# A change to a kernel

A Trainium2 kernel in raw Bass. Each change is traced through the code before it is run; then its result is given, and at the end why.

## The inputs

From the reference program:

~~~python
kernel_name = 'mk_adaln_ffn_d1_seqx_r2_e0f863'
~~~

The reference program's inputs, by name, type and shape:

~~~text
x: float32 [16, 512, 512]
itok_B_0_2: int32 [16]
L0_cond_W1: float32 [512, 128]
L0_cond_b1: float32 [128]
L0_cond_v: float32 [128]
L0_ffn_ln_gamma: float32 [512]
L0_ffn_ln_beta: float32 [512]
L0_ffn_fc1_q: int32 [512, 2048]
L0_ffn_fc1_scales: float32 [4, 2048]
L0_ffn_fc1_bias: float32 [2048]
L0_ffn_fc2_q: int32 [2048, 512]
L0_ffn_fc2_scales: float32 [16, 512]
L0_ffn_fc2_bias: float32 [512]
~~~

## The kernel

This version passes the check below.

~~~python
from contextlib import ExitStack
import concourse.bass as bass
from concourse import mybir
ALU = mybir.AluOpType
ACT = mybir.ActivationFunctionType
AX_X = mybir.AxisListType.X
F32 = mybir.dt.float32
F32R = mybir.dt.float32r
I32 = mybir.dt.int32
P = 128
Q = 32
NEG = -1e30
EPS = 1e-5
def build(nc, x, itok, cond_w, cond_b, cond_v, gamma, beta, fc1_q, fc1_s, fc1_b, fc2_q, fc2_s, fc2_b, out):
    B, S, D = x.shape
    F = fc1_q.shape[1]
    NJ = S // P
    ND = D // P
    NF = F // P
    NG = NF // ND
    assert tuple(cond_w.shape) == (D, P)
    assert S == 512 and D == 512 and NJ == 4 and ND == 4 and NF == 16 and B % 2 == 0
    SLOT = 544
    POOL_CONSTS = 7
    A_STEPS = 50
    with ExitStack() as ctx:
        def sb(name, shape, dt=F32):
            return ctx.enter_context(nc.sbuf_tensor(name, shape, dt))
        def sem(name):
            return ctx.enter_context(nc.semaphore(name))
        with ExitStack() as raw:
            q1, s1, q2, s2 = (raw.enter_context(nc.sbuf_tensor(name, shape, dt)) for name, shape, dt in (
                ("fc1_codes", [P, ND, F], I32), ("fc1_scaled", [P, ND, F], F32),
                ("fc2_codes", [P, NF, D], I32), ("fc2_scaled", [P, NF, D], F32)))
        w1_hi = sb("w1_hi", [P, ND, F], F32R)
        w1_lo = sb("w1_lo", [P, ND, F], F32R)
        w2_hi = sb("w2_hi", [P, NF, D], F32R)
        w2_lo = sb("w2_lo", [P, NF, D], F32R)
        wc_hi = sb("wc_hi", [P, ND, P], F32R)
        wc_lo = sb("wc_lo", [P, ND, P], F32R)
        hT_hi = sb("hT_hi", [P, ND, S], F32R)
        hT_lo = sb("hT_lo", [P, ND, S], F32R)
        xt = [sb(f"x{p}", [P, NJ, D]) for p in range(2)]
        scratch = sb("scratch", [P, NJ * SLOT])
        xs_hi = [sb(f"xs_hi{i}", [P, D], F32R) for i in range(2)]
        xs_lo = [sb(f"xs_lo{i}", [P, D], F32R) for i in range(2)]
        with ExitStack() as shared:
            h_f = [shared.enter_context(nc.sbuf_tensor(f"h_f{i}", [P, S], F32)) for i in range(2)]
        part_hi = sb("part_hi", [P, S], F32R)
        part_lo = sb("part_lo", [P, S], F32R)
        coef = sb("coef", [P, S], F32R)
        u_rows = sb("u_rows", [P, D], F32R)
        e_all = sb("e_all", [P, NJ, Q])
        y_f = [sb(f"y_f{i}", [P, S]) for i in range(2)]
        y_hi = [sb(f"y_hi{i}", [P, S], F32R) for i in range(2)]
        y_lo = [sb(f"y_lo{i}", [P, S], F32R) for i in range(2)]
        b2h = sb("b2h", [P, D])
        ident = sb("ident", [P, P])
        v_bc = sb("v_bc", [P, P])
        sgn = sb("sgn", [P, P])
        u_sums = sb("u_sums", [P, Q])
        ident_q = sb("ident_q", [P, Q])
        row_kind = sb("row_kind", [P, 4])
        sgn_blk = sb("sgn_blk", [P, NJ])
        pen_sel = sb("pen_sel", [P, NJ])
        pen_own = sb("pen_own", [P, NJ])
        ones = sb("ones", [P, Q])
        b1c = sb("b1c", [P, 1])
        v_col = sb("v_col", [P, 1])
        gam = sb("gam", [P, ND])
        bet = sb("bet", [P, ND])
        b1 = sb("b1", [P, NF])
        tok_i = sb("tok_i", [P, B], I32)
        tok = sb("tok", [P, B])
        is0 = sb("is0", [P, B])
        is1 = sb("is1", [P, B])
        row_i = sb("row_i", [P, NJ], I32)
        blk_i = sb("blk_i", [P, NJ], I32)
        blk_d = sb("blk_d", [P, NJ])
        part_i = sb("part_i", [P, 2], I32)
        part_f = sb("part_f", [P, 2])
        row_f = sb("row_f", [P, NJ])
        row_a = sb("row_a", [P, NJ])
        row_b = sb("row_b", [P, NJ])
        par = sb("par", [P, B, 8])
        cur = sb("cur", [P, 8])
        pen_p = sb("pen_p", [P, P])
        columns4 = sb("columns4", [P, 12 * NJ])
        taken = iter(range(12))
        def small():
            k = next(taken)
            return columns4[:, k * NJ:(k + 1) * NJ]
        pen_c = small()
        blk_max = small()
        s_col = small()
        e_arg = small()
        m_sel = small()
        m_col = sb("m_col", [P, 1])
        dcnt = small()
        c_row = small()
        stats = sb("stats", [P, NJ, 6])
        mv = sb("mv", [P, NJ, 2])
        ve = small()
        nt = small()
        rs_i = small()
        rstd = [small() for _ in range(2)]
        th = scratch[:, 0:S]
        sc_row = scratch[:, SLOT:SLOT + S]
        fwd = scratch[:, 2 * SLOT:2 * SLOT + S + 1]
        bwd = scratch[:, 3 * SLOT:3 * SLOT + S + 1]
        p_f = scratch[:, 2 * SLOT:2 * SLOT + S]
        c_f = scratch[:, 3 * SLOT:3 * SLOT + S]
        pooled = [scratch[:, J * SLOT:J * SLOT + D] for J in range(NJ)]
        wc_f = scratch[:, SLOT:SLOT + ND * P]
        def by_block(ap):
            return ap.rearrange("p (j n) -> p j n", j=NJ)
        def f32(ap):
            return ap.bitcast(F32)
        def bank(name):
            return ctx.enter_context(nc.psum_tensor(name, [P, 512], F32))
        z_ps = [bank(f"z_ps{r}") for r in range(NJ)]
        y_ps = [bank(f"y_ps{i}") for i in range(2)]
        a_ps = [bank(f"a_ps{i}") for i in range(2)]
        wc_in = sem("wc_in")
        cond_in = sem("cond_in")
        v_ready = sem("v_ready")
        const_in = sem("const_in")
        tok_in = sem("tok_in")
        bias_in = sem("bias_in")
        x_in = [[sem(f"x_in{p}_{J}") for J in range(NJ)] for p in range(2)]
        stored = [sem(f"stored{J}") for J in range(NJ)]
        pool_const = sem("pool_const")
        dve_const = sem("dve_const")
        dve_step = sem("dve_step")
        cond_ready = sem("cond_ready")
        w_in = [sem(f"w_in{g}") for g in range(2 * ND)]
        w_unit = [sem(f"w_unit{g}") for g in range(2 * ND)]
        xt_tr = sem("xt_tr")
        xt_hi = sem("xt_hi")
        xt_ready = sem("xt_ready")
        at_done = sem("at_done")
        tanh_done = sem("tanh_done")
        sc_mm = sem("sc_mm")
        sc_ready = sem("sc_ready")
        args_ready = sem("args_ready")
        exp_done = sem("exp_done")
        pc_ready = sem("pc_ready")
        xs_ready = sem("xs_ready")
        xs_used = sem("xs_used")
        usum_done = sem("usum_done")
        usum_ready = sem("usum_ready")
        dsum_done = sem("dsum_done")
        c_ready = sem("c_ready")
        u_done = sem("u_done")
        u_hi = sem("u_hi")
        u_ready = sem("u_ready")
        pz_done = sem("pz_done")
        pooled_done = sem("pooled_done")
        res_added = sem("res_added")
        bias_added = sem("bias_added")
        h_ready = sem("h_ready")
        h_tr = sem("h_tr")
        h_affine = sem("h_affine")
        hT_hi_done = sem("hT_hi_done")
        hT_done = sem("hT_done")
        fc1_done = sem("fc1_done")
        silu_done = sem("silu_done")
        yhi_done = sem("yhi_done")
        split_done = sem("split_done")
        fc2_done = sem("fc2_done")
        final_done = sem("final_done")
        last_rows = sem("last_rows")
        LAST = 2 * NF - 4
        PE_PLAN = {3: [("T", 0)], 4: [("AT", 0), ("T", 1)], 5: [("AT", 1), ("T", 2)], 6: [("AT", 2), ("T", 3)],
                   7: [("AT", 3)], 8: [("SC", 0)], 14: [("USUM", 0), ("U", 0)], 16: [("DSUM", 0)],
                   18: [("PZ", 0)], 19: [("PZ", 1)], 20: [("PZ", 2)], 21: [("PZ", 3)]}
        ACT_PLAN = {3: [("XT", 0)], 4: [("XT", 1)], 5: [("XT", 2)], 6: [("XT", 3)], 7: [("TANH", 0)],
                    8: [("SC", 0)], 12: [("EXP", 0)], 14: [("U", 0)], 18: [("PZ", 0)], 19: [("PZ", 1)],
                    20: [("PZ", 2)], 21: [("PZ", 3)]}
        DVE_PLAN = {3: [("XT", 0)], 4: [("XT", 1)], 5: [("XT", 2)], 6: [("XT", 3)], 7: [("PAR", 0)],
                    8: [("SCAN", 0)], 9: [("COLS", 0)], 10: [("ROWMAX", 0)], 11: [("ARGS", 0)], 12: [("XS", 0)],
                    13: [("PC", 0)], 14: [("USUM", 0)], 15: [("U", 0), ("XS", 1)], 16: [("DSUM", 0)],
                    18: [("LN", 0), ("XS", 2)], 19: [("LN", 1), ("XS", 3)], 20: [("LN", 2)], 21: [("LN", 3)],
                    22: [("RSTD", 0)], 23: [("H", 0)]}
        PE_FIRST = [("AT", 0), ("AT", 1), ("AT", 2), ("AT", 3), ("SC", 0), ("USUM", 0), ("U", 0), ("DSUM", 0),
                    ("PZ", 0), ("PZ", 1), ("PZ", 2), ("PZ", 3)]
        ACT_FIRST = [("XT", 0), ("XT", 1), ("XT", 2), ("XT", 3), ("TANH", 0), ("SC", 0), ("W", 0), ("EXP", 0), ("U", 0),
                     ("PZ", 0), ("PZ", 1), ("PZ", 2), ("W", ND), ("PZ", 3)]
        DVE_FIRST = [("XT", 0), ("XT", 1), ("XT", 2), ("XT", 3), ("PAR", 0), ("D", 0), ("SCAN", 0), ("COLS", 0),
                     ("ROWMAX", 0), ("ARGS", 0), ("XS", 0), ("XS", 1), ("USUM", 0), ("PC", 0), ("U", 0), ("DSUM", 0),
                     ("XS", 2), ("XS", 3), ("L", 0), ("LN", 0), ("D", ND), ("LN", 1), ("LN", 2), ("LN", 3),
                     ("RSTD", 0), ("H", 0), ("L", ND)]
        DVE_LATE = {0: [("D", 1)], 1: [("D", 5)], 2: [("L", 1)], 3: [("D", 2), ("L", 5)], 4: [("D", 6)], 5: [("L", 2)],
                    6: [("L", 6)], 15: [("D", 3)], 16: [("D", 7)], 17: [("L", 3)], 19: [("L", 7)]}
        ACT_LATE = {1: [1], 2: [5], 4: [2], 5: [6], 16: [3], 17: [7]}
        def is_first(a):
            return isinstance(a, int) and a == 0
        def is_last(b):
            return isinstance(b, int) and b == B - 1
        def xs_buffers(a, n):
            return (hT_hi[:, n, :], hT_lo[:, n, :]) if is_first(a) else (xs_hi[n % 2][:], xs_lo[n % 2][:])
        def xt_buffers(a, s):
            if is_first(a):
                return z_ps[s][:], hT_hi[:, s, :], hT_lo[:, s, :]
            return a_ps[0][:], part_hi[:], part_lo[:]
        def w_views(g):
            part = slice((g % ND) * NG, (g % ND + 1) * NG)
            if g < ND:
                cols = slice(part.start * P, part.stop * P)
                return tuple(t[:, :, cols] for t in (q1, s1, w1_hi, w1_lo))
            return tuple(t[:, part, :] for t in (q2, s2, w2_hi, w2_lo))
        block = ctx.enter_context(nc.Block())
        @block.sync
        def _(sp):
            x_dram = x.rearrange("b (j p) d -> (b j) p d", p=P)
            out_dram = out.rearrange("b (j p) d -> (b j) p d", p=P)
            def load_x(a, p):
                for J in range(NJ):
                    sp.dma_start(xt[p][:, J, :], x_dram[bass.ds(a * NJ + J, 1), :, :].rearrange("a p d -> p (a d)")).then_inc(x_in[p][J], 16)
            def store(b, p, J):
                sp.wait_ge(final_done, b * NJ + (J + 1))
                sp.dma_start(out_dram[bass.ds(b * NJ + J, 1), :, :].rearrange("a p d -> p (a d)"), xt[p][:, J, :]).then_inc(stored[J], 16)
            def load_w1(g):
                cols = slice(g * NG * P, (g + 1) * NG * P)
                sp.dma_start(q1[:, :, cols], fc1_q[:, cols].rearrange("(c p) f -> p c f", p=P)).then_inc(w_in[g], 16)
                sp.dma_start(s1[:, :, cols], fc1_s[:, cols].rearrange("(o k) f -> o k f", o=1).to_broadcast([P, ND, NG * P])).then_inc(w_in[g], 16)
            def load_w2(g):
                rows = slice(g * NG, (g + 1) * NG)
                sp.dma_start(q2[:, rows, :], fc2_q[g * NG * P:(g + 1) * NG * P, :].rearrange("(k p) d -> p k d", p=P)).then_inc(w_in[ND + g], 16)
                sp.dma_start(s2[:, rows, :], fc2_s[rows, :].rearrange("(o k) d -> o k d", o=1).to_broadcast([P, NG, D])).then_inc(w_in[ND + g], 16)
            load_x(0, 0)
            load_w1(0)
            load_w2(0)
            sp.dma_start(gam[:], gamma.rearrange("(c p) -> p c", p=P), allow_slow_non_contiguous=True).then_inc(const_in, 16)
            sp.dma_start(bet[:], beta.rearrange("(c p) -> p c", p=P), allow_slow_non_contiguous=True).then_inc(const_in, 16)
            sp.dma_start(b1[:], fc1_b.rearrange("(c p) -> p c", p=P), allow_slow_non_contiguous=True).then_inc(const_in, 16)
            sp.dma_start(b2h[:], fc2_b.rearrange("(o d) -> o d", o=1).to_broadcast([P, D])).then_inc(bias_in, 16)
            load_w1(1)
            load_w2(1)
            load_x(1, 1)
            for g in range(2, ND):
                load_w1(g)
                load_w2(g)
            def turn(b, p):
                for J in range(NJ):
                    store(b - 1, p, J)
                for J in range(NJ):
                    sp.wait_ge(stored[J], b * 16)
                    sp.dma_start(xt[p][:, J, :], x_dram[bass.ds((b + 1) * NJ + J, 1), :, :].rearrange("a p d -> p (a d)")).then_inc(x_in[p][J], 16)
            with sp.Fori(0, B // 2 - 1) as i:
                turn(i * 2 + 1, 0)
                turn(i * 2 + 2, 1)
            for b in (B - 2, B - 1):
                for J in range(NJ):
                    store(b, b % 2, J)
            for J in range(NJ):
                sp.wait_ge(stored[J], 16 * B)
        @block.gpsimd
        def _(pool):
            done = [0]
            def link(ins):
                done[0] += 1
                ins.then_inc(pool_const, 1)
                pool.wait_ge(pool_const, done[0])
            link(nc.gpsimd.iota(row_i[:], pattern=[[P, NJ]], base=0, channel_multiplier=1))
            link(nc.gpsimd.iota(blk_i[:], pattern=[[1, NJ]], base=0, channel_multiplier=0))
            link(nc.gpsimd.memset(ident[:], 0.0))
            link(nc.gpsimd.affine_select(out=ident[:], in_=ident[:], compare_op=ALU.not_equal, fill=1.0, base=0,
                                         pattern=[[-1, P]], channel_multiplier=1))
            link(nc.gpsimd.memset(sgn[:], 0.0))
            link(nc.gpsimd.affine_select(out=sgn[:], in_=sgn[:], compare_op=ALU.is_ge, fill=1.0, base=0,
                                         pattern=[[-1, P]], channel_multiplier=1))
            link(nc.gpsimd.affine_select(out=sgn[:], in_=sgn[:], compare_op=ALU.is_ge, fill=-1.0, base=0,
                                         pattern=[[1, P]], channel_multiplier=-1))
            assert done[0] == POOL_CONSTS
            def residual(a, p, J):
                pool.wait_ge(pooled_done, a * NJ + (J + 1))
                nc.gpsimd.tensor_tensor(xt[p][:, J, :], xt[p][:, J, :], pooled[J], ALU.add).then_inc(res_added, 1)
            def bias(a, p, J):
                pool.wait_ge(res_added, a * NJ + (J + 1))
                if J == 0:
                    pool.wait_ge(h_ready, a * NJ + NJ)
                nc.gpsimd.tensor_tensor(xt[p][:, J, :], xt[p][:, J, :], b2h[:], ALU.add).then_inc(bias_added, 1)
            def stage_a(a, p):
                for J in range(NJ):
                    residual(a, p, J)
                for J in range(NJ):
                    bias(a, p, J)
            pool.wait_ge(bias_in, 16)
            link(nc.gpsimd.tensor_scalar(b2h[:], b2h[:], 0.5, None, ALU.mult))
            stage_a(0, 0)
            with pool.Fori(0, B // 2 - 1) as i:
                stage_a(i * 2 + 1, 1)
                stage_a(i * 2 + 2, 0)
            stage_a(B - 1, 1)
        @block.scalar
        def _(act):
            act.dma_start(wc_f.rearrange("p (c a) -> p c a", c=ND), cond_w.rearrange("(c p) a -> p c a", p=P)).then_inc(wc_in, 16)
            act.dma_start(tok_i[:], itok.rearrange("(o d) -> o d", o=1).to_broadcast([P, B])).then_inc(tok_in, 16)
            act.dma_start(v_col[:], cond_v.rearrange("(p o) -> p o", o=1)).then_inc(cond_in, 16)
            act.dma_start(b1c[:], cond_b.rearrange("(p o) -> p o", o=1)).then_inc(cond_in, 16)
            def copy(o, i):
                return nc.scalar.activation(o, i, ACT.Copy)
            def xt_hi_part(a, s):
                act.wait_ge(xt_tr, a * NJ + (s + 1))
                if s >= 1 and not is_first(a):
                    act.wait_ge(at_done, a * NJ + s)
                bank, hi, _ = xt_buffers(a, s)
                copy(hi, bank).then_inc(xt_hi, 1)
            def tanh(a, _):
                if is_first(a):
                    act.wait_ge(cond_in, 16 * 2)
                act.wait_ge(at_done, a * NJ + NJ)
                nc.scalar.activation(th, a_ps[1][:], ACT.Tanh, bias=b1c[:, 0:1]).then_inc(tanh_done, 1)
            def scores(a, _):
                act.wait_ge(sc_mm, a + 1)
                copy(sc_row, a_ps[0][:]).then_inc(sc_ready, 1)
            def exps(a, _):
                act.wait_ge(args_ready, a + 1)
                nc.scalar.activation(e_all[:, :, 0:3], e_arg[:].rearrange("p (j o) -> p j o", o=1).to_broadcast([P, NJ, 3]),
                                     ACT.Exp).then_inc(exp_done, 1)
                nc.scalar.activation(c_f, c_f, ACT.Exp, bias=m_col[:, 0:1]).then_inc(exp_done, 1)
                for J in range(NJ):
                    blk = p_f[:, J * P:(J + 1) * P]
                    nc.scalar.activation(blk, blk, ACT.Exp, bias=s_col[:, J:J + 1]).then_inc(exp_done, 1)
            def u_hi_part(a, _):
                act.wait_ge(u_done, a + 1)
                copy(u_rows[:], a_ps[0][:]).then_inc(u_hi, 1)
            def pool_rows(a, J):
                if J == 0:
                    act.wait_ge(c_ready, a + 1)
                act.wait_ge(pz_done, a * NJ + (J + 1))
                nc.scalar.activation(pooled[J], a_ps[J % 2][:], ACT.Copy, scale=c_row[:, J:J + 1]).then_inc(pooled_done, 1)
            def h_scaled(a, c):
                act.wait_ge(h_tr, a * ND + (c + 1))
                if c >= 2:
                    act.wait_ge(hT_done, a * ND + (c - 1))
                nc.scalar.activation(h_f[c % 2][:], a_ps[c % 2][:], ACT.Identity, bias=bet[:, c:c + 1],
                                     scale=gam[:, c:c + 1]).then_inc(h_affine, 1)
            steps = {"XT": xt_hi_part, "TANH": tanh, "SC": scores, "EXP": exps, "U": u_hi_part, "PZ": pool_rows}
            def silu(b, k):
                act.wait_ge(fc1_done, b * NF + (k + 1))
                if k >= 2 or not is_first(b):
                    act.wait_ge(split_done, b * NF + (k - 1))
                nc.scalar.activation(y_f[k % 2][:], y_ps[k % 2][:], ACT.Silu, bias=b1[:, k:k + 1]).then_inc(silu_done, 1)
            def w_hi_part(g):
                _, wf, hi, _ = w_views(g)
                act.wait_ge(w_unit[g], 1)
                nc.scalar.activation(hi, wf, ACT.Copy, scale=1.0 if g < ND else 0.5).then_inc(w_unit[g], 1)
            def ffn(b, with_a, first=False):
                for k in range(2):
                    silu(b, k)
                for h in range(LAST):
                    if h % 2 == 0:
                        silu(b, h // 2 + 2)
                    if first:
                        for g in ACT_LATE.get(h, []):
                            w_hi_part(g)
                    if with_a:
                        for name, n in ACT_PLAN.get(h, []):
                            steps[name](b + 1, n)
                if with_a:
                    for c in range(ND):
                        h_scaled(b + 1, c)
            for name, n in ACT_FIRST:
                if name == "W":
                    w_hi_part(n)
                else:
                    steps[name](0, n)
            act.wait_ge(const_in, 16 * 3)
            for c in range(ND):
                h_scaled(0, c)
            ffn(0, True, True)
            ffn(1, True)
            with act.Fori(1, B // 2 - 1) as i:
                ffn(i * 2, True)
                ffn(i * 2 + 1, True)
            ffn(B - 2, True)
            ffn(B - 1, False)
        @block.vector
        def _(dve):
            v = nc.vector
            done = [0]
            def link(ins):
                done[0] += 1
                ins.then_inc(dve_const, 1)
                dve.wait_ge(dve_const, done[0])
            link(v.memset(e_all[:], 0.0))
            link(v.memset(ones[:], 1.0))
            dve.wait_ge(pool_const, 2)
            link(v.tensor_scalar(part_i[:, 0:1], row_i[:, 0:1], 5, None, ALU.logical_shift_right))
            link(v.tensor_scalar(part_i[:, 1:2], row_i[:, 0:1], Q - 1, None, ALU.bitwise_and))
            link(v.tensor_copy(part_f[:], part_i[:]))
            for kind, row, value in ((1, 2, -1.0), (2, 1, -1.0), (3, 0, 1.0)):
                link(v.tensor_scalar(row_kind[:, kind:kind + 1], part_f[:, 1:2], float(row), value, ALU.is_equal, ALU.mult))
            link(v.tensor_copy(blk_d[:], blk_i[:]))
            link(v.tensor_scalar(blk_d[:], blk_d[:], part_f[:, 0:1], None, ALU.subtract))
            link(v.tensor_scalar(sgn_blk[:], blk_d[:], 1.0, -1.0, ALU.min, ALU.max))
            link(v.tensor_scalar(pen_sel[:], blk_d[:], 0.0, NEG, ALU.not_equal, ALU.mult))
            link(v.tensor_scalar(pen_own[:], blk_d[:], 0.0, NEG, ALU.is_equal, ALU.mult))
            link(v.tensor_copy(row_f[:], row_i[:]))
            link(v.tensor_scalar(row_a[:], row_f[:], float(S - 2), None, ALU.subtract))
            link(v.tensor_scalar(row_b[:], row_f[:], -1.0, 1.0, ALU.mult, ALU.add))
            dve.wait_ge(wc_in, 16)
            wc_flat = [t[:].rearrange("p c a -> p (c a)") for t in (wc_hi, wc_lo)]
            link(v.tensor_copy(wc_flat[0], wc_f))
            v.tensor_tensor(wc_flat[1], wc_f, f32(wc_flat[0]), ALU.subtract).then_inc(cond_ready, 1)
            def token_params():
                dve.wait_ge(cond_in, 16 * 2)
                v.tensor_copy(v_bc[:], v_col[:, 0:1].to_broadcast([P, P])).then_inc(v_ready, 1)
                dve.wait_ge(tok_in, 16)
                link(v.tensor_copy(tok[:], tok_i[:]))
                link(v.tensor_scalar(is0[:], tok[:], 0.0, None, ALU.is_equal))
                link(v.tensor_scalar(is1[:], tok[:], 1.0, None, ALU.is_equal))
                link(v.tensor_tensor(par[:, :, 0], is1[:], is0[:], ALU.subtract))
                link(v.tensor_scalar(par[:, :, 1], tok[:], 0.0, NEG, ALU.not_equal, ALU.mult))
                link(v.tensor_scalar(par[:, :, 2], tok[:], 1.0, NEG, ALU.not_equal, ALU.mult))
                link(v.tensor_scalar(par[:, :, 3], par[:, :, 0], 0.0, NEG, ALU.not_equal, ALU.mult))
                for J in range(NJ):
                    cnt = par[:, :, 4 + J]
                    link(v.tensor_scalar(cnt, is0[:], row_a[:, J:J + 1], float(S - 1), ALU.mult, ALU.add))
                    link(v.scalar_tensor_tensor(cnt, is1[:], row_b[:, J:J + 1], cnt, ALU.mult, ALU.add))
                dve.wait_ge(pool_const, POOL_CONSTS)
                link(v.tensor_reduce(ident_q[:], ident[:].rearrange("p (q n) -> p n q", n=Q), AX_X, ALU.add))
            class Chain:
                def __init__(self, a):
                    self.base, self.n = a * A_STEPS, 0
                def count(self, ins):
                    self.n += 1
                    ins.then_inc(dve_step, 1)
                def wait(self):
                    dve.wait_ge(dve_step, self.base + self.n)
                def __call__(self, ins):
                    self.count(ins)
                    self.wait()
            def xt_lo_part(a, s, p, ch):
                dve.wait_ge(xt_hi, a * NJ + (s + 1))
                bank, hi, lo = xt_buffers(a, s)
                v.tensor_tensor(lo, bank, f32(hi), ALU.subtract).then_inc(xt_ready, 1)
            def split_x(a, n, p, ch):
                dve.wait_ge(x_in[p][n], a * 8 + (16 - 8 * p))
                if is_first(a):
                    dve.wait_ge(at_done, NJ)
                else:
                    dve.wait_ge(xs_used, a * NJ + (n - 1))
                hi, lo = xs_buffers(a, n)
                ch(v.tensor_copy(hi, xt[p][:, n, :]))
                v.tensor_tensor(lo, xt[p][:, n, :], f32(hi), ALU.subtract).then_inc(xs_ready, 1)
            def params(a, _, p, ch):
                flat = par[:].rearrange("p b k -> p (b k)")
                ch(v.tensor_copy(cur[:], flat[:, bass.ds(a * 8, 8)]))
                ch(v.tensor_scalar(pen_p[:], sgn[:], cur[:, 0:1], NEG, ALU.is_equal, ALU.mult))
                ch(v.tensor_scalar(pen_c[:], sgn_blk[:], cur[:, 0:1], NEG, ALU.is_equal, ALU.mult))
                ch(v.tensor_tensor(pen_c[:], pen_c[:], pen_own[:], ALU.min))
            def scans(a, _, p, ch):
                dve.wait_ge(sc_ready, a + 1)
                ch(v.memset(fwd[:, 0:1], NEG))
                ch(v.memset(bwd[:, S:S + 1], NEG))
                ch(v.tensor_tensor_scan(fwd[:, 1:S + 1], sc_row, sc_row, NEG, ALU.max, ALU.max))
                ch(v.tensor_tensor_scan(bwd[:, 0:S][:, ::-1], sc_row[:, ::-1], sc_row[:, ::-1], NEG, ALU.max, ALU.max))
            def columns(a, _, p, ch):
                ch(v.tensor_reduce(blk_max[:], by_block(sc_row), AX_X, ALU.max))
                ch(v.tensor_tensor(by_block(th), by_block(sc_row), ident[:].rearrange("p (o n) -> p o n", o=1).to_broadcast([P, NJ, P]), ALU.mult))
                ch(v.tensor_reduce(s_col[:], by_block(th), AX_X, ALU.add))
                ch(v.tensor_tensor(e_arg[:], s_col[:], blk_max[:], ALU.subtract))
                ch(v.tensor_tensor(m_sel[:], blk_max[:], pen_sel[:], ALU.add))
                ch(v.tensor_reduce(m_col[:], m_sel[:], AX_X, ALU.max))
            def row_max(a, _, p, ch):
                ch(v.tensor_tensor(th, fwd[:, 0:S], bwd[:, 1:S + 1], ALU.max))
                ch(v.tensor_scalar(sc_row, fwd[:, 1:S + 1], cur[:, 1:2], None, ALU.add))
                ch(v.scalar_tensor_tensor(sc_row, bwd[:, 0:S], cur[:, 2:3], sc_row, ALU.add, ALU.max))
                ch(v.scalar_tensor_tensor(sc_row, th, cur[:, 3:4], sc_row, ALU.add, ALU.max))
            def exp_args(a, _, p, ch):
                ch(v.tensor_tensor(by_block(p_f), pen_p[:].rearrange("p (o n) -> p o n", o=1).to_broadcast([P, NJ, P]), by_block(sc_row), ALU.subtract))
                v.tensor_tensor(by_block(c_f), pen_c[:].rearrange("p (n o) -> p n o", o=1).to_broadcast([P, NJ, P]), by_block(sc_row),
                                ALU.subtract).then_inc(args_ready, 1)
            def split_pc(a, _, p, ch):
                dve.wait_ge(exp_done, a * 6 + 6)
                ch(v.tensor_copy(part_hi[:], p_f))
                ch(v.tensor_tensor(part_lo[:], p_f, f32(part_hi[:]), ALU.subtract))
                ch(v.tensor_copy(coef[:], c_f))
                v.scalar_tensor_tensor(coef[:], f32(coef[:]), row_kind[:, 1:2], c_f, ALU.mult, ALU.add).then_inc(pc_ready, 1)
            def move_usum(a, _, p, ch):
                dve.wait_ge(usum_done, a + 1)
                v.tensor_scalar(u_sums[:], a_ps[1][:, 0:1].to_broadcast([P, Q]), row_kind[:, 3:4], None, ALU.mult).then_inc(usum_ready, 1)
            def row_scale(a, _, p, ch):
                dve.wait_ge(dsum_done, a + 1)
                ch(v.tensor_tensor(by_block(th[:, 0:P]), by_block(a_ps[1][:, 0:P]),
                                   ident_q[:].rearrange("p (o n) -> p o n", o=1).to_broadcast([P, NJ, Q]), ALU.mult))
                ch(v.tensor_reduce(dcnt[:], by_block(th[:, 0:P]), AX_X, ALU.add))
                ch(v.tensor_tensor(dcnt[:], dcnt[:], cur[:, 4:4 + NJ], ALU.mult))
                v.reciprocal(c_row[:], dcnt[:]).then_inc(c_ready, 1)
            def split_u(a, _, p, ch):
                dve.wait_ge(u_hi, a + 1)
                v.scalar_tensor_tensor(u_rows[:], f32(u_rows[:]), row_kind[:, 2:3], a_ps[0][:], ALU.mult, ALU.add).then_inc(u_ready, 1)
            def row_stats(a, J, p, ch):
                dve.wait_ge(pooled_done, a * NJ + (J + 1))
                ch(v.bn_stats(stats[:, J, :], pooled[J]))
            def row_rstd(a, _, p, ch):
                ch.count(v.memset(ve[:], EPS))
                for J in range(NJ):
                    ch.count(v.bn_aggr(mv[:, J, :], stats[:, J, :]))
                ch.wait()
                ch(v.tensor_tensor(ve[:], mv[:, :, 1], ve[:], ALU.add))
                ch(v.tensor_scalar(rs_i[:].bitcast(I32), ve[:].bitcast(I32), 1, None, ALU.logical_shift_right))
                ch(v.tensor_scalar(rstd[0][:].bitcast(I32), rs_i[:].bitcast(I32), -1.0, float(0x5f3759df), ALU.mult, ALU.add))
                for n in range(3):
                    y, new = rstd[n % 2], rstd[(n + 1) % 2]
                    ch(v.tensor_tensor(nt[:], y[:], y[:], ALU.mult))
                    ch(v.scalar_tensor_tensor(nt[:], nt[:], -0.5, ve[:], ALU.mult, ALU.mult))
                    ch(v.scalar_tensor_tensor(new[:], nt[:], 1.5, y[:], ALU.add, ALU.mult))
            def normalise(a, _, p, ch):
                for J in range(NJ):
                    dve.wait_ge(res_added, a * NJ + (J + 1))
                    v.tensor_scalar(pooled[J], pooled[J], mv[:, J, 0:1], rstd[1][:, J:J + 1], ALU.subtract,
                                    ALU.mult).then_inc(h_ready, 1)
            def split_h(a, c):
                dve.wait_ge(h_affine, a * ND + (c + 1))
                if c == 0 and not is_first(a):
                    dve.wait_ge(fc1_done, a * NF)
                f = h_f[c % 2][:]
                v.tensor_copy(hT_hi[:, c, :], f).then_inc(hT_hi_done, 1)
                dve.wait_ge(hT_hi_done, a * ND + (c + 1))
                v.tensor_tensor(hT_lo[:, c, :], f, f32(hT_hi[:, c, :]), ALU.subtract).then_inc(hT_done, 1)
            steps = {"XT": xt_lo_part, "PAR": params, "SCAN": scans, "COLS": columns, "ROWMAX": row_max,
                     "ARGS": exp_args, "PC": split_pc, "USUM": move_usum, "DSUM": row_scale,
                     "XS": split_x, "U": split_u, "LN": row_stats, "RSTD": row_rstd, "H": normalise}
            def dequantise(g):
                q, sc, _, _ = w_views(g)
                dve.wait_ge(w_in[g], 32)
                v.scalar_tensor_tensor(sc, q, -128.0, sc, ALU.add, ALU.mult).then_inc(w_unit[g], 1)
            def w_lo_part(g):
                _, wf, hi, lo = w_views(g)
                dve.wait_ge(w_unit[g], 2)
                if g < ND:
                    v.tensor_tensor(lo, wf, f32(hi), ALU.subtract).then_inc(w_unit[g], 1)
                else:
                    v.scalar_tensor_tensor(lo, wf, 0.5, f32(hi), ALU.mult, ALU.subtract).then_inc(w_unit[g], 1)
            def split_y(b, k):
                dve.wait_ge(silu_done, b * NF + (k + 1))
                if k >= 2 or not is_first(b):
                    dve.wait_ge(fc2_done, b * NF + (k - 1))
                v.tensor_copy(y_hi[k % 2][:], y_f[k % 2][:]).then_inc(yhi_done, 1)
                dve.wait_ge(yhi_done, b * NF + (k + 1))
                v.tensor_tensor(y_lo[k % 2][:], y_f[k % 2][:], f32(y_hi[k % 2][:]), ALU.subtract).then_inc(split_done, 1)
            def finish(b, p):
                if not is_last(b):
                    dve.wait_ge(fc2_done, b * NF + NF)
                for r in range(NJ):
                    if is_last(b):
                        dve.wait_ge(last_rows, r + 1)
                    dve.wait_ge(bias_added, b * NJ + (r + 1))
                    v.tensor_tensor(xt[p][:, r, :], z_ps[r][:], xt[p][:, r, :], ALU.add).then_inc(final_done, 1)
            def ffn(b, p, with_a, first=False):
                ch = Chain(b + 1)
                split_y(b, 0)
                for h in range(LAST + 1):
                    if h % 2 == 0:
                        split_y(b, h // 2 + 1)
                    if first:
                        for name, g in DVE_LATE.get(h, []):
                            if name == "D":
                                dequantise(g)
                            else:
                                w_lo_part(g)
                    if with_a:
                        for name, n in DVE_PLAN.get(h, []):
                            steps[name](b + 1, n, 1 - p, ch)
                if with_a:
                    assert ch.n == A_STEPS, ch.n
                    for c in range(ND):
                        split_h(b + 1, c)
                finish(b, p)
            ch = Chain(0)
            for name, n in DVE_FIRST:
                if name == "D":
                    dequantise(n)
                elif name == "L":
                    w_lo_part(n)
                else:
                    if name == "PAR":
                        token_params()
                    steps[name](0, n, 0, ch)
            for c in range(ND):
                split_h(0, c)
            ffn(0, 0, True, True)
            ffn(1, 1, True)
            with dve.Fori(1, B // 2 - 1) as i:
                ffn(i * 2, 0, True)
                ffn(i * 2 + 1, 1, True)
            ffn(B - 2, 0, True)
            ffn(B - 1, 1, False)
        @block.tensor
        def _(pe):
            mm = nc.tensor.matmul
            def transpose_x(a, s, p):
                if s == 0:
                    for J in range(NJ):
                        pe.wait_ge(x_in[p][J], a * 8 + (16 - 8 * p))
                if s >= 1:
                    pe.wait_ge(xt_ready, a * NJ + s)
                bank = xt_buffers(a, s)[0]
                for J in range(NJ):
                    last = nc.tensor.transpose(bank[:, J * P:(J + 1) * P], xt[p][:, J, s * P:(s + 1) * P], ident[:])
                last.then_inc(xt_tr, 1)
            def transpose_first_x():
                for J in range(NJ):
                    pe.wait_ge(x_in[0][J], 16)
                    for s in range(ND):
                        last = nc.tensor.transpose(xt_buffers(0, s)[0][:, J * P:(J + 1) * P], xt[0][:, J, s * P:(s + 1) * P], ident[:])
                        if J == NJ - 1:
                            last.then_inc(xt_tr, 1)
            def project(a, s, p):
                pe.wait_ge(xt_ready, a * NJ + (s + 1))
                if s == 0 and is_first(a):
                    pe.wait_ge(cond_ready, 1)
                o = a_ps[1][:]
                _, hi, lo = xt_buffers(a, s)
                mm(o, wc_hi[:, s, :], hi, start=(s == 0), stop=False)
                mm(o, wc_hi[:, s, :], lo, start=False, stop=False)
                mm(o, wc_lo[:, s, :], hi, start=False, stop=(s == ND - 1)).then_inc(at_done, 1)
            def scores(a, _, p):
                pe.wait_ge(tanh_done, a + 1)
                if is_first(a):
                    pe.wait_ge(v_ready, 1)
                mm(a_ps[0][:], v_bc[:], th, start=True, stop=True).then_inc(sc_mm, 1)
            def quadrant(q):
                return slice(q * Q, (q + 1) * Q), dict(tile_position=(0, q * Q))
            def u_sum(a, _, p):
                pe.wait_ge(exp_done, a * 6 + 1)
                for L in range(NJ):
                    rows, place = quadrant(L)
                    last = mm(a_ps[0][rows, :], e_all[:, L, :], xt[p][:, L, :], start=True, stop=True, **place)
                last.then_inc(u_done, 1)
            def e_sums(a, _, p):
                pe.wait_ge(exp_done, a * 6 + 1)
                for L in range(NJ):
                    rows, place = quadrant(L)
                    last = mm(a_ps[1][rows, 0:2], e_all[:, L, :], ones[:, 0:2], start=True, stop=True, **place)
                last.then_inc(usum_done, 1)
            def p_sums(a, _, p):
                pe.wait_ge(exp_done, a * 6 + 6)
                pe.wait_ge(usum_ready, a + 1)
                for n, (left, right) in enumerate(((ones, p_f), (u_sums, c_f))):
                    for q in range(P // Q):
                        rows, place = quadrant(q)
                        last = mm(by_block(a_ps[1][rows, 0:P]), left[:], by_block(right)[:, :, rows],
                                  start=(n == 0), stop=(n == 1), **place)
                last.then_inc(dsum_done, 1)
            def pool_block(a, J, p):
                o, cols = a_ps[J % 2][:], slice(J * P, (J + 1) * P)
                if J == 0:
                    pe.wait_ge(pc_ready, a + 1)
                    pe.wait_ge(u_ready, a + 1)
                elif J == 1:
                    pe.wait_ge(c_ready, a + 1)
                else:
                    pe.wait_ge(pooled_done, a * NJ + (J - 1))
                pe.wait_ge(xs_ready, a * NJ + (J + 1))
                hi, lo = xs_buffers(a, J)
                mm(o, part_hi[:, cols], hi, start=True, stop=False)
                mm(o, part_hi[:, cols], lo, start=False, stop=False)
                mm(o, part_lo[:, cols], hi, start=False, stop=False).then_inc(xs_used, 1)
                mm(o, coef[:, cols], u_rows[:], start=False, stop=True).then_inc(pz_done, 1)
            def transpose_h(a, c):
                if c == 0:
                    pe.wait_ge(h_ready, a * NJ + NJ)
                if c >= 2:
                    pe.wait_ge(h_affine, a * ND + (c - 1))
                for J in range(NJ):
                    last = nc.tensor.transpose(a_ps[c % 2][:, J * P:(J + 1) * P], pooled[J][:, c * P:(c + 1) * P], ident[:])
                last.then_inc(h_tr, 1)
            steps = {"T": transpose_x, "AT": project, "SC": scores, "U": u_sum, "USUM": e_sums, "DSUM": p_sums,
                     "PZ": pool_block}
            def fc1(b, k):
                if k >= 2 or not is_first(b):
                    pe.wait_ge(silu_done, b * NF + (k - 1))
                if is_first(b) and k % NG == 0:
                    pe.wait_ge(w_unit[k // NG], 3)
                o, cols = y_ps[k % 2][:], slice(k * P, (k + 1) * P)
                for c in range(ND):
                    if k == 0:
                        pe.wait_ge(hT_done, b * ND + (c + 1))
                    mm(o, w1_hi[:, c, cols], hT_hi[:, c, :], start=(c == 0), stop=False)
                    mm(o, w1_hi[:, c, cols], hT_lo[:, c, :], start=False, stop=False)
                    last = mm(o, w1_lo[:, c, cols], hT_hi[:, c, :], start=False, stop=(c == ND - 1))
                last.then_inc(fc1_done, 1)
            def fc2(b, k):
                if is_first(b) and k % NG == 0:
                    pe.wait_ge(w_unit[ND + k // NG], 3)
                pe.wait_ge(split_done, b * NF + (k + 1))
                if k == 0 and not is_first(b):
                    pe.wait_ge(final_done, b * NJ)
                for r in range(NJ):
                    rows = slice(r * P, (r + 1) * P)
                    mm(z_ps[r][:], y_hi[k % 2][:, rows], w2_hi[:, k, :], start=(k == 0), stop=False)
                    mm(z_ps[r][:], y_hi[k % 2][:, rows], w2_lo[:, k, :], start=False, stop=False)
                    last = mm(z_ps[r][:], y_lo[k % 2][:, rows], w2_hi[:, k, :], start=False, stop=(k == NF - 1))
                    if is_last(b) and k == NF - 1:
                        last.then_inc(last_rows, 1)
                if not (is_last(b) and k == NF - 1):
                    last.then_inc(fc2_done, 1)
            def ffn(b, p, with_a):
                for h in range(LAST):
                    if h % 2 == 0:
                        fc1(b, h // 2 + 2)
                    else:
                        fc2(b, h // 2)
                    if with_a:
                        for name, n in PE_PLAN.get(h, []):
                            steps[name](b + 1, n, 1 - p)
                if with_a:
                    transpose_h(b + 1, 0)
                    transpose_h(b + 1, 1)
                fc2(b, NF - 2)
                if with_a:
                    transpose_h(b + 1, 2)
                    transpose_h(b + 1, 3)
                fc2(b, NF - 1)
                if with_a:
                    fc1(b + 1, 0)
                    fc1(b + 1, 1)
            pe.wait_ge(pool_const, 4)
            transpose_first_x()
            for name, n in PE_FIRST:
                steps[name](0, n, 0)
            for c in range(ND):
                transpose_h(0, c)
            fc1(0, 0)
            fc1(0, 1)
            ffn(0, 0, True)
            ffn(1, 1, True)
            with pe.Fori(1, B // 2 - 1) as i:
                ffn(i * 2, 0, True)
                ffn(i * 2 + 1, 1, True)
            ffn(B - 2, 0, True)
            ffn(B - 1, 1, False)
_INS = ['x', 'itok_B_0_2', 'L0_cond_W1', 'L0_cond_b1', 'L0_cond_v', 'L0_ffn_ln_gamma', 'L0_ffn_ln_beta',
        'L0_ffn_fc1_q', 'L0_ffn_fc1_scales', 'L0_ffn_fc1_bias', 'L0_ffn_fc2_q', 'L0_ffn_fc2_scales',
        'L0_ffn_fc2_bias']
def kernel(**inputs):
    import numpy as _np
    import concourse.bacc as _bacc
    from concourse import mybir as _mybir
    from concourse.bass_utils import run_bass_kernel_spmd as _run
    nc = _bacc.Bacc("TRN2", target_bir_lowering=False, num_devices=1)
    arrays, args = {}, []
    for name in _INS:
        a = _np.ascontiguousarray(inputs[name])
        arrays[f"in_{name}_dram"] = a
        args.append(nc.dram_tensor(f"in_{name}_dram", a.shape, _mybir.dt.from_np(a.dtype), kind="ExternalInput").ap())
    shape = arrays["in_x_dram"].shape
    args.append(nc.dram_tensor("out_0_dram", shape, _mybir.dt.float32, kind="ExternalOutput").ap())
    build(nc, *args)
    r = _run(nc, [arrays], core_ids=[0])
    return r.results[0]["out_0_dram"]
~~~

## The check

Each version is built for the chip and then run in the instruction-level simulator with its race detector on. The run must end, and the outputs must be finite and agree with the reference within bounds. A version can fail by a data race, a semaphore race, a deadlock, NaN or inf, wrong values, a read of memory that it has not written, or a refusal by the build. The simulator fills memory that was never written with NaN and refuses most reads of bytes that still belong to an earlier tile. The race detector takes semaphore waits and drains, with what follows from them, as order. Queue order serves between TensorE's matmuls and transposes, except in the row-tile case below; on another engine it does not order a compute instruction's write after an earlier compute instruction's read, whatever the distance. It also counts as data races, when nothing orders them, two engines on one PSUM bank and 32-partition quadrant, reads included; two matmuls from different row tiles of one tiling mode into one bank and quadrant; and two Pool instructions in which different Q7 cores both read or both write the same 16 partitions, the cores being counted from each operand's start partition. A wait on an engine's compute instruction covers its earlier compute instructions. Most reads of SBUF or PSUM bytes last written under another tensor's name are refused, padding included.

## Change 1, to the kernel above

~~~diff
--- before.py
+++ after.py
@@ -42,6 +42,8 @@
         hT_lo = sb("hT_lo", [P, ND, S], F32R)
         xt = [sb(f"x{p}", [P, NJ, D]) for p in range(2)]
         scratch = sb("scratch", [P, NJ * SLOT])
+        with ExitStack() as early:
+            x_cols = [early.enter_context(nc.sbuf_tensor(f"x_cols{s}", [P, S], F32)) for s in range(ND)]
         xs_hi = [sb(f"xs_hi{i}", [P, D], F32R) for i in range(2)]
         xs_lo = [sb(f"xs_lo{i}", [P, D], F32R) for i in range(2)]
         with ExitStack() as shared:
@@ -111,6 +113,7 @@
         p_f = scratch[:, 2 * SLOT:2 * SLOT + S]
         c_f = scratch[:, 3 * SLOT:3 * SLOT + S]
         pooled = [scratch[:, J * SLOT:J * SLOT + D] for J in range(NJ)]
+        xt_rows = [scratch[:, s * SLOT:s * SLOT + S] for s in range(ND)]
         wc_f = scratch[:, SLOT:SLOT + ND * P]
         def by_block(ap):
             return ap.rearrange("p (j n) -> p j n", j=NJ)
@@ -136,6 +139,8 @@
         w_in = [sem(f"w_in{g}") for g in range(2 * ND)]
         w_unit = [sem(f"w_unit{g}") for g in range(2 * ND)]
         xt_tr = sem("xt_tr")
+        cols_in = [sem(f"cols_in{s}") for s in range(ND)]
+        turned = sem("turned")
         xt_hi = sem("xt_hi")
         xt_ready = sem("xt_ready")
         at_done = sem("at_done")
@@ -171,13 +176,13 @@
         final_done = sem("final_done")
         last_rows = sem("last_rows")
         LAST = 2 * NF - 4
-        PE_PLAN = {3: [("T", 0)], 4: [("AT", 0), ("T", 1)], 5: [("AT", 1), ("T", 2)], 6: [("AT", 2), ("T", 3)],
-                   7: [("AT", 3)], 8: [("SC", 0)], 14: [("USUM", 0), ("U", 0)], 16: [("DSUM", 0)],
+        PE_PLAN = {4: [("AT", 0)], 5: [("AT", 1)], 6: [("AT", 2)], 7: [("AT", 3)], 8: [("SC", 0)], 14: [("USUM", 0), ("U", 0)], 16: [("DSUM", 0)],
                    18: [("PZ", 0)], 19: [("PZ", 1)], 20: [("PZ", 2)], 21: [("PZ", 3)]}
         ACT_PLAN = {3: [("XT", 0)], 4: [("XT", 1)], 5: [("XT", 2)], 6: [("XT", 3)], 7: [("TANH", 0)],
                     8: [("SC", 0)], 12: [("EXP", 0)], 14: [("U", 0)], 18: [("PZ", 0)], 19: [("PZ", 1)],
                     20: [("PZ", 2)], 21: [("PZ", 3)]}
-        DVE_PLAN = {3: [("XT", 0)], 4: [("XT", 1)], 5: [("XT", 2)], 6: [("XT", 3)], 7: [("PAR", 0)],
+        DVE_PLAN = {2: [("TURN", 0)], 3: [("TURN", 1), ("XT", 0)], 4: [("TURN", 2), ("XT", 1)],
+                    5: [("TURN", 3), ("XT", 2)], 6: [("XT", 3)], 7: [("PAR", 0)],
                     8: [("SCAN", 0)], 9: [("COLS", 0)], 10: [("ROWMAX", 0)], 11: [("ARGS", 0)], 12: [("XS", 0)],
                     13: [("PC", 0)], 14: [("USUM", 0)], 15: [("U", 0), ("XS", 1)], 16: [("DSUM", 0)],
                     18: [("LN", 0), ("XS", 2)], 19: [("LN", 1), ("XS", 3)], 20: [("LN", 2)], 21: [("LN", 3)],
@@ -202,7 +207,8 @@
         def xt_buffers(a, s):
             if is_first(a):
                 return z_ps[s][:], hT_hi[:, s, :], hT_lo[:, s, :]
-            return a_ps[0][:], part_hi[:], part_lo[:]
+            hi, lo = ((part_hi, part_lo), (coef, u_rows))[s % 2]
+            return xt_rows[s], hi[:], lo[:]
         def w_views(g):
             part = slice((g % ND) * NG, (g % ND + 1) * NG)
             if g < ND:
@@ -217,6 +223,13 @@
             def load_x(a, p):
                 for J in range(NJ):
                     sp.dma_start(xt[p][:, J, :], x_dram[bass.ds(a * NJ + J, 1), :, :].rearrange("a p d -> p (a d)")).then_inc(x_in[p][J], 16)
+            x_split = x.rearrange("b (i q) d -> b q i d", q=Q)
+            def load_columns(a):
+                for s in range(ND):
+                    for j in range(P // Q):
+                        cols = slice(s * P + j * Q, s * P + (j + 1) * Q)
+                        sp.dma_start(x_cols[s][j * Q:(j + 1) * Q, :].rearrange("q (i d) -> q i d", d=Q),
+                                     x_split[bass.ds(a, 1), :, :, cols].rearrange("a q i d -> q (a i) d")).then_inc(cols_in[s], 16)
             def store(b, p, J):
                 sp.wait_ge(final_done, b * NJ + (J + 1))
                 sp.dma_start(out_dram[bass.ds(b * NJ + J, 1), :, :].rearrange("a p d -> p (a d)"), xt[p][:, J, :]).then_inc(stored[J], 16)
@@ -238,10 +251,13 @@
             load_w1(1)
             load_w2(1)
             load_x(1, 1)
+            load_columns(1)
             for g in range(2, ND):
                 load_w1(g)
                 load_w2(g)
             def turn(b, p):
+                sp.wait_ge(xs_used, (b + 1) * NJ)
+                load_columns(b + 1)
                 for J in range(NJ):
                     store(b - 1, p, J)
                 for J in range(NJ):
@@ -302,11 +318,14 @@
             def copy(o, i):
                 return nc.scalar.activation(o, i, ACT.Copy)
             def xt_hi_part(a, s):
-                act.wait_ge(xt_tr, a * NJ + (s + 1))
-                if s >= 1 and not is_first(a):
-                    act.wait_ge(at_done, a * NJ + s)
-                bank, hi, _ = xt_buffers(a, s)
-                copy(hi, bank).then_inc(xt_hi, 1)
+                if is_first(a):
+                    act.wait_ge(xt_tr, s + 1)
+                else:
+                    act.wait_ge(turned, (a - 1) * ND + (s + 1))
+                    if s >= 2:
+                        act.wait_ge(at_done, a * NJ + (s - 1))
+                whole, hi, _ = xt_buffers(a, s)
+                copy(hi, whole).then_inc(xt_hi, 1)
             def tanh(a, _):
                 if is_first(a):
                     act.wait_ge(cond_in, 16 * 2)
@@ -433,10 +452,15 @@
                 def __call__(self, ins):
                     self.count(ins)
                     self.wait()
+            def turn_columns(a, s, p, ch):
+                if s == 0:
+                    dve.wait_ge(h_tr, a * ND)
+                dve.wait_ge(cols_in[s], a * 64)
+                v.transpose(xt_rows[s], x_cols[s][:]).then_inc(turned, 1)
             def xt_lo_part(a, s, p, ch):
                 dve.wait_ge(xt_hi, a * NJ + (s + 1))
-                bank, hi, lo = xt_buffers(a, s)
-                v.tensor_tensor(lo, bank, f32(hi), ALU.subtract).then_inc(xt_ready, 1)
+                whole, hi, lo = xt_buffers(a, s)
+                v.tensor_tensor(lo, whole, f32(hi), ALU.subtract).then_inc(xt_ready, 1)
             def split_x(a, n, p, ch):
                 dve.wait_ge(x_in[p][n], a * 8 + (16 - 8 * p))
                 if is_first(a):
@@ -522,7 +546,7 @@
                 v.tensor_copy(hT_hi[:, c, :], f).then_inc(hT_hi_done, 1)
                 dve.wait_ge(hT_hi_done, a * ND + (c + 1))
                 v.tensor_tensor(hT_lo[:, c, :], f, f32(hT_hi[:, c, :]), ALU.subtract).then_inc(hT_done, 1)
-            steps = {"XT": xt_lo_part, "PAR": params, "SCAN": scans, "COLS": columns, "ROWMAX": row_max,
+            steps = {"TURN": turn_columns, "XT": xt_lo_part, "PAR": params, "SCAN": scans, "COLS": columns, "ROWMAX": row_max,
                      "ARGS": exp_args, "PC": split_pc, "USUM": move_usum, "DSUM": row_scale,
                      "XS": split_x, "U": split_u, "LN": row_stats, "RSTD": row_rstd, "H": normalise}
             def dequantise(g):
@@ -593,16 +617,6 @@
         @block.tensor
         def _(pe):
             mm = nc.tensor.matmul
-            def transpose_x(a, s, p):
-                if s == 0:
-                    for J in range(NJ):
-                        pe.wait_ge(x_in[p][J], a * 8 + (16 - 8 * p))
-                if s >= 1:
-                    pe.wait_ge(xt_ready, a * NJ + s)
-                bank = xt_buffers(a, s)[0]
-                for J in range(NJ):
-                    last = nc.tensor.transpose(bank[:, J * P:(J + 1) * P], xt[p][:, J, s * P:(s + 1) * P], ident[:])
-                last.then_inc(xt_tr, 1)
             def transpose_first_x():
                 for J in range(NJ):
                     pe.wait_ge(x_in[0][J], 16)
@@ -670,7 +684,7 @@
                 for J in range(NJ):
                     last = nc.tensor.transpose(a_ps[c % 2][:, J * P:(J + 1) * P], pooled[J][:, c * P:(c + 1) * P], ident[:])
                 last.then_inc(h_tr, 1)
-            steps = {"T": transpose_x, "AT": project, "SC": scores, "U": u_sum, "USUM": e_sums, "DSUM": p_sums,
+            steps = {"AT": project, "SC": scores, "U": u_sum, "USUM": e_sums, "DSUM": p_sums,
                      "PZ": pool_block}
             def fc1(b, k):
                 if k >= 2 or not is_first(b):
~~~

### Trace

1. Hunks in order.
 - `x_cols` (4 × [P,512] F32, 8 KiB) is placed in a closed stack, so `xs_hi`/`xs_lo` (8 KiB) take the same bytes.
 - `xt_rows[s]` are views of `scratch`, columns s*544 to s*544+512.
 - New semaphores are `cols_in[0..3]` and `turned`.
 - `PE_PLAN` loses the four "T" steps; `DVE_PLAN` gains "TURN" at h=2..5.
 - `xt_buffers` for a≥1 returns `xt_rows[s]` with (`part_hi`,`part_lo`) or (`coef`,`u_rows`).
 - SP gains `load_columns`, once for a=1 and once in each `turn`, after a wait on `xs_used`.
 - `xt_hi_part` waits on `turned` and, for s≥2, on `at_done`.
 - `turn_columns` is new on VectorE; `transpose_x` goes, with its `x_in` and `xt_ready` waits.

2. Data layout. Is the result really x transposed? The DMA puts x[a, i*32+q, s*128+j*32+d] at `x_cols[s][j*32+q, i*32+d]`, with i in 0..15. The Trainium skill's VectorE page says that the engine transposes 32×32 blocks independently. Block (j,i) turned in place gives row j*32+d, column i*32+q: feature by token, which is what `project` needs. Both operands are SBUF F32 [128,512]. The DMA shapes are [32,16,32] on both sides with a contiguous last dim. Values are right.

3. `cols_in` counts. Four DMAs of 16 per s and per batch make 64. `dve.wait_ge(cols_in[s], a * 64)` asks 64 for a=1 and 128 for a=2, always the full total. The next group is issued only after `xs_used`, long after that wait, so no later increment can stand in for it.

4. `x_cols` against `xs_hi`/`xs_lo`. For a=0, `xs_buffers` uses `hT`, so the shared bytes are first written by `load_columns(1)` under the name `x_cols` and read under that name. `split_x` at h=12 overwrites them: TURN's `turned` is awaited by ScalarE, whose `xt_hi` is awaited by VectorE in XT, so all four reads are ordered before it. Reloading in `turn(1,0)` waits `xs_used` ≥ 8, the four PZ of a=0 plus four of a=1. The increment sits on the third matmul, the last reader of `hi`, and covers the two before it. Closed by `sp.wait_ge(xs_used, (b + 1) * NJ)`.

5. Can that wait hang? `xs_used` 8 needs `pool_block(1, …)` in `ffn(0)`, which needs x(1) and columns(1), both issued before any turn. In general `turn(b)` needs batch b pooled in `ffn(b-1)`, fed by `turn(b-1)`. The last trip, b=B-2, loads columns(B-1), used in `ffn(B-2)`. No cycle appears.

6. `xt_rows` over the old `pooled`. `dve.wait_ge(h_tr, a * ND)`: for a=1 it asks 4, all of `transpose_h(0, …)`; for a middle a, the last transposes of batch a-1. Pool's reads are covered by `res_added`, awaited in `normalise`. Later `tanh` overwrites slot 0 after `at_done` a*4+4, which follows `xt_ready` and so both the ScalarE and the VectorE reads. The bytes stay under the name `scratch`.

7. `part_hi`/`coef` reuse. s=2 reuses the s=0 pair; ScalarE waits `at_done` a*4+1, which is `project(a,0)`. s=3 waits a*4+2. The lo writes follow through `xt_hi`. Before s=0 and s=1, TensorE's reads in `pool_block(a-1)` precede the `transpose_h` that `h_tr` reports, and VectorE's `split_h` reads of `h_f` (same bytes as `part_hi`/`part_lo`) precede the TURN that ScalarE awaits. `split_pc` rewrites `coef` after `exp_done`, which follows `at_done` a*4+4.

8. PSUM. `project(a,0)` writes `a_ps[1]`, last read by ScalarE's `h_scaled(a-1,3)`. It waits `xt_ready`, then `xt_hi`, and that ScalarE instruction follows `h_scaled`. `a_ps[0]` is next written by `scores` after `tanh_done`. Both are ordered.

9. Waits lost with `transpose_x`. The `xt_ready` wait stood for bank reuse that is gone. The other was `pe.wait_ge(x_in[p][J], a * 8 + (16 - 8 * p))` for J=0..3, TensorE's only wait on the x loads for a≥1. Who else on TensorE reads `xt`? `u_sum`: `mm(a_ps[0][rows, :], e_all[:, L, :], xt[p][:, L, :], …)` for L=0..3. Its one wait is `pe.wait_ge(exp_done, a * 6 + 1)`.

10. Does any chain bring `x_in` to that point? `exp_done` a*6+1 follows `args_ready`, VectorE h=11. The remaining `x_in` waits are in `split_x`: XS 0 at h=12, XS 1 at h=15, XS 2 at h=18, XS 3 at h=19. At h=15, "U" precedes XS 1, and `split_u` waits `u_hi`, which needs `u_done`, set by `u_sum` itself. So the waits on `x_in[p][1..3]` always come after `u_sum`. `pool_block`'s `xs_ready` also comes later, and `fc1`/`fc2` waits concern `hT_done` of earlier batches, `silu_done`, `split_done`, `final_done` and weights. Pool's residual touches `xt` only after `pooled_done`.

11. Could `cols_in` cover the x loads? For a=1, `load_x(1, 1)` precedes `load_columns(1)` on SP, but the Trainium skill's DMA page says that completion is not FIFO per issuing engine and that only a DMA's own full semaphore shows its data landed. For a=2, `turn(1, 0)` issues the columns first, then waits for stores, and only then loads x into `xt[0]`, so `cols_in` cannot cover it at all. The write of `xt[p][:, 1..3, :]` by DMA and its read by `u_sum` have nothing between them. In time the a=1 data probably landed long before, so values may be right there; the missing order remains on every schedule.

12. Weighing. The layout, counts, aliasing and slot reuse close. The one fault is the lost `x_in` wait ahead of `u_sum`, first met at a=1, h=14 of `ffn(0)`, and again in every later batch. It is an unordered DMA write and TensorE read of SBUF, so a data race is expected.

Verdict before the run: it fails with a data race (chance of passing: 5 in 100).

### Result

The version failed with a data race.

~~~text
RaceCondition: Single-core race (core 0)
READ(x0) without proper synchronization with prior op WRITE(x0) that updates x_in0_0 to 32, but this READ only waited on x_in0_0 >= 16. The prior op is SDMA packets on HWDGE queue of SP (qSPDynamicHW) engines 0,1,2,3,4,5,6,7,8,9,10,11,12,13,14,15 (#64 on engine 0).
Prior Instruction I-231 :  SP DMACopy out=[dt.float32@x0_set:[[2048, 128], [1, 512]], R64[SP_bcreg0_lo:SP_bcreg0_hi]] in=[dt.float32@in_x_dram_set:R[SP_tmp_229][[512, 128], [1, 512]], R64[SP_bcreg0_lo:SP_bcreg0_hi]] queue=qSPDynamicHW mode=Copy oob_is_err=True cce_op=AluOpType.bypass single_packet=False ant_dge_precooked=True  update:S[x_in0_0]+=16
Current Instruction I-4052 :  PE Matmult wait:S[exp_done]>=13 out=[dt.float32@a_ps0_set:[[512, 32], [1, 512]]] in=[dt.float32@x0_set:[[2048, 128], [1, 512]], dt.float32@e_all_set:[[128, 128], [1, 32]]] start_tensor_calc=True stop_tensor_calc=True tile_size=(128, 32) tile_position=(0, 0) 
~~~

## Trying a fix

Steps 9 to 11 found this fault. I-4052 waits `exp_done` ≥ 13, so it is `u_sum` with a=2, L=0; its order reaches only `x_in0_0` ≥ 16, while batch 2's load brings 32. The repair waits in `u_sum` for each block's load.

~~~diff
--- before.py
+++ after.py
@@ -645,4 +645,5 @@
                 for L in range(NJ):
                     rows, place = quadrant(L)
+                    pe.wait_ge(x_in[p][L], a * 8 + (16 - 8 * p))
                     last = mm(a_ps[0][rows, :], e_all[:, L, :], xt[p][:, L, :], start=True, stop=True, **place)
                 last.then_inc(u_done, 1)
~~~

The wait asks 16 for batches 0 and 1 and 32 for batch 2, the full total each time. Pool's later reads inherit it through `pooled_done`. No cycle arises: batch a's load needs stores of batch a-2 and `xs_used` at a*4, both finished without this `u_sum`. The next load into the buffer follows `stored`, so no increment races the wait. What remains is a second fault hidden after batch 2's `u_sum`; the reloads and reuse of `x_cols` recount cleanly. Chance of passing: 88 in 100.

The patched version passed the check.

The run confirms that the wait closes the race, and no second fault showed behind it; the patched version was not run on a chip. The patch cures the fault and keeps the whole change. For batch 0 the wait adds nothing, since `transpose_first_x` already waits for 16. The same four waits put on VectorE before the increment of `args_ready` would also order `u_sum`.

## Why change 1 failed

The deciding rule, from the Trainium skill's DMA page, is that landed data is known only from the full completion count. A reader needs that count behind it, by its own wait or through a chain; the full count of a later DMA serves as well where its increments are ordered after the load's writes on every SDMA engine that the load used.

In the starting kernel the `x_in` wait in `transpose_x` gave it: `u_sum` came later on TensorE and inherited it. VectorE's wait for block 0, in `split_x` at h=12, comes after the `args_ready` increment at h=11, so it cannot stand in.

A chip has the same hazard: a late load would give `u_sum` old bytes. How often it would strike there is not run.

The trace in hindsight. The trace's verdict was right. Steps 9 and 10 decided it, by listing the waits that left with `transpose_x`.

Step 12 is false in "first met at a=1": the read reported is at a=2, and a=1 passed unreported.

Step 11 is false in "only a DMA's own full semaphore shows its data landed". The skill makes the increment land after every earlier write from that SDMA engine. `load_columns(1)` has outer dim 32, so likely k=16, like `load_x(1, 1)` issued before it; its full counts then cover that load. By the same ordering, step 11's "have nothing between them" and "the missing order remains on every schedule" do not hold for a=1; they hold from a=2 on.

Steps 10 and 11 are too narrow in "`x_in[p][1..3]`" and "`xt[p][:, 1..3, :]`": block 0 is unordered too, and is the block named. The patched version rightly waits for all four.

To carry over. When a block is removed together with its semaphore waits, list every later reader on that engine of the same buffer and find a chain from the load to each. A wait on another engine helps only if it precedes the increment that the reader waits for.
